# A change to a kernel

A Trainium2 kernel in Tile for eight cores. Each change is traced through the code before it is run; then its result is given, and at the end why.

## The inputs

From the reference program:

~~~python
kernel_name = 'mk_xattn_seq_d1_seqx_r4_ac4c1b'
_drawn_inputs = setup_float32
def setup_float32(seed: int=0):
    np.random.seed(seed)
    _w = jnp.asarray
    def _rec_inputs():
        import jax
        import jax.numpy as jnp
        _rk = jax.random.key(0)
        x = -0.0002928 + 1 * jax.random.normal(jax.random.fold_in(_rk, 1), (8, 256, 256), jnp.float32)
        _lenS = 256 - jax.random.randint(jax.random.fold_in(_rk, 7), (8,), 0, max(1, 256 // 4) + 1, jnp.int32)
        _lenS2 = 256 - jax.random.randint(jax.random.fold_in(_rk, 8), (8,), 0, max(1, 256 // 4) + 1, jnp.int32)
        _ctx_768P = jax.random.normal(jax.random.fold_in(_rk, 11), (8, 16, 192), jnp.float32)
        _ctx_768c = jax.random.dirichlet(jax.random.fold_in(_rk, 511), 0.3 * jnp.ones((16,), jnp.float32), (8, 256))
        _ctx_768t = jnp.einsum('bsk,bkd->bsd', _ctx_768c, _ctx_768P)
        _ctx_768t = _ctx_768t * jax.lax.rsqrt(jnp.mean(jnp.square(_ctx_768t)) + 1e-12) * 0.953939
        ctx_768 = 2.09791e-05 + 1.00001 * (_ctx_768t + 0.3 * jax.random.normal(jax.random.fold_in(_rk, 611), (8, 256, 192), jnp.float32))
        return (x, ctx_768)
    x, ctx_768 = _rec_inputs()
    def _L0_xattn_setup():
        import jax, jax.numpy as jnp
        import numpy as np
        D_Q, D_CTX, N_HEADS, HEAD_DIM = (256, 192, 16, 64)
        INNER = N_HEADS * HEAD_DIM
        EPS = 1e-05
        def _layernorm(x, gamma, beta):
            mu = jnp.mean(x, axis=-1, keepdims=True)
            var = jnp.var(x, axis=-1, keepdims=True)
            return (x - mu) * jax.lax.rsqrt(var + EPS) * gamma + beta
        key = jax.random.key(0)
        ks = jax.random.split(key, 8)
        B, NQ, NC = (4, 256, 256)
        s_q = 1.0 / np.sqrt(D_Q)
        s_c = 1.0 / np.sqrt(D_CTX)
        s_i = 1.0 / np.sqrt(INNER)
        return {'x': jax.random.normal(ks[0], (B, NQ, D_Q), jnp.float32), 'context': jax.random.normal(ks[1], (B, NC, D_CTX), jnp.float32), 'Wq': jax.random.normal(ks[2], (D_Q, INNER), jnp.float32) * s_q, 'Wk': jax.random.normal(ks[3], (D_CTX, INNER), jnp.float32) * s_c, 'Wv': jax.random.normal(ks[4], (D_CTX, INNER), jnp.float32) * s_c, 'Wo': jax.random.normal(ks[5], (INNER, D_Q), jnp.float32) * s_i, 'bo': jnp.zeros((D_Q,), jnp.float32), 'gamma': jnp.ones((D_Q,), jnp.float32), 'beta': jnp.zeros((D_Q,), jnp.float32)}
    _L0_xattn_all = _L0_xattn_setup()
    _L0_xattn_in = {k: v for k, v in _L0_xattn_all.items() if k in ('Wq', 'Wk', 'Wv', 'Wo', 'bo', 'gamma', 'beta')}
    del _L0_xattn_all
    return {'x': x, 'ctx_768': ctx_768, 'L0_xattn_Wq': _L0_xattn_in['Wq'], 'L0_xattn_Wk': _L0_xattn_in['Wk'], 'L0_xattn_Wv': _L0_xattn_in['Wv'], 'L0_xattn_Wo': _L0_xattn_in['Wo'], 'L0_xattn_bo': _L0_xattn_in['bo'], 'L0_xattn_gamma': _L0_xattn_in['gamma'], 'L0_xattn_beta': _L0_xattn_in['beta']}
def setup_float32(seed=0):
    import zlib
    import numpy as np
    out = dict(_drawn_inputs(seed))
    spreads = {'L0_xattn_bo': (0.0, 0.1), 'L0_xattn_gamma': (1.0, 0.2), 'L0_xattn_beta': (0.0, 0.309)}
    factors = {}
    for name, (base, spread) in spreads.items():
        noise = np.random.default_rng([zlib.crc32(name.encode()), seed]).standard_normal(out[name].shape)
        drawn = base * np.exp(spread * noise) if base else spread * noise
        out[name] = jnp.asarray(drawn.astype(out[name].dtype))
    for name, factor in factors.items():
        out[name] = (out[name] * factor).astype(out[name].dtype)
    return out
def setup_inputs():
    return {k: jnp.asarray(v).astype(jnp.bfloat16) for k, v in setup_float32(0).items()}
~~~

## The kernel

This version passes the check below.

~~~python
import concourse.bass as bass
import concourse.tile as tile
from concourse import mybir
from concourse.libnrt import PhysicalAddress, get_dma_mask_from_physical, logical_to_physical_core_id
BF = mybir.dt.bfloat16
F32 = mybir.dt.float32
ACT = mybir.ActivationFunctionType
ALU = mybir.AluOpType
ET = mybir.EngineType
SHIFT = 24.0
R_LO, R_HI = 1e-31, 1e27
def input_shard_spec():
    ax = ("core_a", "core_b", "hbm")
    return {"x": (ax, None, None), "ctx_768": (ax, None, None)}
def _target(arm, rank):
    phys = logical_to_physical_core_id(arm.logical - rank, arm.node_id_4)
    pa = PhysicalAddress.from_phys(phys, node_id=arm.node_id_4)
    return pa, get_dma_mask_from_physical(int(arm) % 128, phys)
def _groups(arm):
    base = arm.logical - arm.logical % 8
    root = logical_to_physical_core_id(base, arm.node_id_4)
    engines = {r: get_dma_mask_from_physical(logical_to_physical_core_id(base + r, arm.node_id_4), root).bit_count()
               for r in range(1, 8)}
    most = max(engines.values())
    near = {r: n for r, n in engines.items() if n == most}
    return [g for g in (near, {r: n for r, n in engines.items() if n != most}) if g]
def _runs(ranks):
    start = 0
    for i in range(1, len(ranks) + 1):
        if i == len(ranks) or ranks[i] != ranks[i - 1] + 1:
            yield slice(ranks[start], ranks[i - 1] + 1)
            start = i
def kernel(tc, ins, outs):
    nc = tc.nc
    x, ctx = ins["x"], ins["ctx_768"]
    wq, wk, wv, wo = (ins["L0_xattn_" + n] for n in ("Wq", "Wk", "Wv", "Wo"))
    bo, gamma, beta = (ins["L0_xattn_" + n] for n in ("bo", "gamma", "beta"))
    out = outs[0]
    with tc.sbuf_pool(name="sb", bufs=1) as sb, tc.psum_pool(name="psS", bufs=2) as psS, \
            tc.psum_pool(name="psm", bufs=4) as psm:
        ctx_sb = sb.tile([128, 2, 192], BF, name="ctx_sb")
        x_sb = sb.tile([128, 2, 256], BF, name="x_sb")
        gb = sb.tile([4, 128], BF, name="gb")
        bo_sb = sb.tile([128, 256], BF, name="bo_sb")
        wka = sb.tile([128, 1024], BF, name="wka")
        wkb = sb.tile([128, 2, 256], BF, name="wkb")
        wva = sb.tile([128, 1024], BF, name="wva")
        wvb = sb.tile([128, 1024], BF, name="wvb")
        wq_sb = sb.tile([128, 2, 1024], BF, name="wq_sb")
        wo_sb = sb.tile([128, 8, 256], BF, name="wo_sb")
        ident = sb.tile([128, 128], BF, name="ident")
        va = sb.tile([128, 2, 16, 65], BF, name="va")
        eps = sb.tile([128, 1], F32, name="eps")
        scr = sb.tile([128, 1], F32, name="scr")
        wz = sb.tile([128, 256], BF, name="wz")
        cTa = sb.tile([128, 256], BF, name="cTa")
        cTb = sb.tile([128, 256], BF, name="cTb")
        st = sb.tile([128, 2, 6], F32, name="st")
        mv = sb.tile([128, 2, 2], F32, name="mv")
        rstd = sb.tile([128, 2, 1], F32, name="rstd")
        xn = sb.tile([128, 2, 256], BF, name="xn")
        gbT = sb.tile([128, 4], F32, name="gbT")
        hT = [sb.tile([128, 256], BF, name=f"hT{k}") for k in range(2)]
        xb = sb.tile([128, 2, 256], F32, name="xb")
        KT = [sb.tile([128, 2, 256], BF, name=f"KT{g}") for g in range(4)]
        QT = [sb.tile([128, 2, 256], BF, name=f"QT{g}") for g in range(4)]
        PT = [sb.tile([128, 2, 2, 2, 128], BF, name=f"PT{u}") for u in range(8)]
        rall = sb.tile([128, 2, 16], F32, name="rall")
        O = [sb.tile([128, 256], BF, name=f"O{u}") for u in range(8)]
        OT = [sb.tile([128, 2, 128], BF, name=f"OT{u}") for u in range(8)]
        y = [sb.tile([128, 1, 256], BF, name=f"y{t}") for t in range(2)]
        y2 = sb.tile([128, 2, 256], BF, name="y2")
        gath2 = sb.tile([128, 8, 2, 256], BF, name="gath2")
        ge = sb.tile([128, 32], F32, name="ge")
        both = sb.tile([128, 32], F32, name="both")
        good = sb.tile([128, 2], BF, name="good")
        goods = sb.tile([128, 8, 2], BF, name="goods")
        ones = sb.tile([128, 1], BF, name="ones")
        total = sb.tile([1, 1], F32, name="total")
        flag = sb.tile([1, 1], mybir.dt.int32, name="flag")
        gath = [[sb.tile([128, 8, 1, 256], BF, name=f"gath{t}{n}") for n in range(2)] for t in range(2)]
        def warm(n):
            ps = psm.tile([128, 256], F32, name="pw", tag="m")
            for _ in range(n):
                nc.tensor.matmul(ps[:], lhsT=wz[:, 0:128], rhs=wz[:], start=True, stop=True)
        def copy(eng, dst, src):
            if eng is nc.scalar:
                nc.scalar.copy(dst, src)
            else:
                nc.vector.tensor_copy(dst, src)
        def proj_ka(h, ps, a):
            for m in range(2):
                c = (4 * h + 2 * a + m) * 128
                nc.tensor.matmul(ps[a][:, m, :], lhsT=wka[:, c:c + 128], rhs=cTa[:], start=m == 0, stop=False)
        def proj_kb(h, ps):
            for m in range(2):
                for a in range(2):
                    r = slice(a * 64, a * 64 + 64)
                    nc.tensor.matmul(ps[a][:, m, :], lhsT=wkb[r, h, m * 128:(m + 1) * 128], rhs=cTb[r, :],
                                     start=False, stop=m == 1)
        ps = {}
        def take(key, pool, shape, dtype=F32):
            tag = "S" if pool is psS else "m"
            ps[key] = pool.tile(shape, dtype, name="p" + "".join(map(str, key)), tag=tag)
            return ps[key]
        def kt(g, eng):
            copy(eng, KT[g][:], pk[g // 2][g % 2][:])
        def q_mm(g, pool):
            p = take(("q", g), pool, [128, 2, 256])
            for m in range(2):
                c = slice((2 * g + m) * 128, (2 * g + m + 1) * 128)
                for k in range(2):
                    nc.tensor.matmul(p[:, m, :], lhsT=wq_sb[:, k, c], rhs=hT[k][:], start=k == 0, stop=k == 1)
        def qt(g, eng):
            copy(eng, QT[g][:], ps["q", g][:])
        def va_mm(t, n):
            p = take(("v", t, n), psm, [128, 512])
            nc.tensor.matmul(p[:], lhsT=cTa[:, t * 128:(t + 1) * 128], rhs=wva[:, n * 512:(n + 1) * 512],
                             start=True, stop=False)
        def vb_mm(n):
            for t in range(2):
                r = slice(t * 64, t * 64 + 64)
                nc.tensor.matmul(ps["v", t, n][:], lhsT=cTb[r, t * 128:(t + 1) * 128],
                                 rhs=wvb[r, n * 512:(n + 1) * 512], start=False, stop=True)
        def v_sb(t, n, eng):
            copy(eng, va[:, t, 8 * n:8 * n + 8, 0:64], ps["v", t, n][:].rearrange("p (h d) -> p h d", d=64))
        def s_mm(u):
            it, g = divmod(u, 4)
            p = take(("s", u), psS, [128, 2, 2, 2, 128])
            for pp in range(2):
                for jt in range(2):
                    for par in range(2):
                        r = slice(par * 64, par * 64 + 64)
                        nc.tensor.matmul(p[:, par, pp, jt, :], lhsT=KT[g][r, pp, jt * 128:(jt + 1) * 128],
                                         rhs=QT[g][r, pp, it * 128:(it + 1) * 128], start=True, stop=True)
        def s_exp(u):
            nc.scalar.activation(PT[u][:], ps["s", u][:], ACT.Exp, bias=-SHIFT)
        def pv_mm(u, pool=psm, q=None):
            it, g = divmod(u, 4)
            heads = range(4) if q is None else range(2 * q, 2 * q + 2)
            p = take(("o", u, q), pool, [128, len(heads), 65])
            for i, h4 in enumerate(heads):
                pp, par = divmod(h4, 2)
                for jt in range(2):
                    nc.tensor.matmul(p[:, i, :], lhsT=PT[u][:, par, pp, jt, :], rhs=va[:, jt, 4 * g + h4, :],
                                     start=jt == 0, stop=jt == 1)
        def rows(u, q):
            it, g = divmod(u, 4)
            return rall[:, it, 4 * g:4 * g + 4] if q is None else rall[:, it, 4 * g + 2 * q:4 * g + 2 * q + 2]
        def recip(u, q=None):
            nc.vector.reciprocal(rows(u, q), ps["o", u, q][:, :, 64])
        def norm(u, q=None):
            o = O[u][:] if q is None else O[u][:, q * 128:(q + 1) * 128]
            o = o.rearrange("p (h d) -> p h d", d=64)
            nc.vector.tensor_tensor(o, ps["o", u, q][:, :, 0:64], rows(u, q).unsqueeze(2).to_broadcast(o.shape),
                                    op=ALU.mult)
        def ot_mm(u, pool=psm, q=None):
            halves = range(2) if q is None else [q]
            p = take(("t", u, q), pool, [128, len(halves), 128], BF)
            for i, h in enumerate(halves):
                nc.tensor.transpose(p[:, i, :], O[u][:, h * 128:(h + 1) * 128], ident[:])
        def ot_sb(u, eng, q=None):
            copy(eng, OT[u][:] if q is None else OT[u][:, q:q + 1, :], ps["t", u, q][:])
        def y_mm(u, q):
            it, g = divmod(u, 4)
            p = take(("y", it), psm, [128, 256]) if g == 0 and q == 0 else ps["y", it]
            nc.tensor.matmul(p[:], lhsT=OT[u][:, q, :], rhs=wo_sb[:, 2 * g + q, :],
                             start=g == 0 and q == 0, stop=g == 3 and q == 1)
        def y_add(it):
            nc.vector.tensor_tensor(y[it][:], ps["y", it][:].unsqueeze(1), xb[:, it:it + 1, :], op=ALU.add)
        V, A = nc.vector, nc.scalar
        H = slice(0, 512), slice(512, 1024)
        with tc.manual_schedule(engines={ET.PE, ET.Activation, ET.DVE, ET.SP, ET.Pool}):
            nc.sync.dma_start(out=ctx_sb[:], in_=ctx[0].rearrange("(p t) c -> p t c", t=2))
            nc.sync.dma_start(out=x_sb[:], in_=x[0].rearrange("(t p) c -> p t c", p=128))
            for h in H:
                nc.sync.dma_start(out=wka[:, h], in_=wk[0:128, h])
            nc.sync.dma_start(out=gb[0:2, :], in_=gamma[:].rearrange("(k p) -> k p", p=128))
            nc.sync.dma_start(out=gb[2:4, :], in_=beta[:].rearrange("(k p) -> k p", p=128))
            nc.sync.dma_start(out=wkb[:], in_=wk[128:192, :].rearrange("p (h a n) -> a p h n", h=2, a=2))
            nc.sync.dma_start(out=wq_sb[:, :, H[0]], in_=wq[:, H[0]].rearrange("(k p) n -> p k n", p=128))
            nc.sync.dma_start(out=wva[:], in_=wv[0:128, :])
            for a in range(2):
                nc.sync.dma_start(out=wvb[a * 64:(a + 1) * 64, :], in_=wv[128:192, :])
            nc.sync.dma_start(out=wq_sb[:, :, H[1]], in_=wq[:, H[1]].rearrange("(k p) n -> p k n", p=128))
            nc.sync.dma_start(out=wo_sb[:], in_=wo[:, :].rearrange("(k p) n -> p k n", p=128))
            nc.vector.memset(wz[:], 0.0)
            nc.vector.memset(eps[:], 1e-5)
            nc.vector.memset(ones[:], 1.0)
            nc.gpsimd.memset(ident[:], 0.0)
            nc.gpsimd.affine_select(out=ident[:], in_=ident[:], compare_op=ALU.not_equal, fill=1.0, base=0,
                                    pattern=[[-1, 128]], channel_multiplier=1)
            nc.gpsimd.memset(va[:, :, :, 64:65], 8.0)
            nc.gpsimd.dma_start(out=bo_sb[:], in_=bo[:].partition_broadcast(128))
            nc.scalar.preload_act_table_set("natural_log_exp_and_others")
            nc.scalar.activation(scr[:], eps[:], ACT.Ln)
            warm(9)
            cpa = psm.tile([128, 256], BF, name="cpa", tag="m")
            cpb = psm.tile([64, 256], BF, name="cpb", tag="m")
            for t in range(2):
                nc.tensor.transpose(cpa[:, t * 128:(t + 1) * 128], ctx_sb[:, t, 0:128], ident[:])
            for t in range(2):
                nc.tensor.transpose(cpb[:, t * 128:(t + 1) * 128], ctx_sb[:, t, 128:192], ident[:])
            nc.scalar.copy(cTa[:], cpa[:])
            for a in range(2):
                nc.scalar.copy(cTb[a * 64:(a + 1) * 64, :], cpb[:])
            warm(1)
            for t in range(2):
                nc.vector.bn_stats(st[:, t, :], x_sb[:, t, :])
            for t in range(2):
                nc.vector.bn_aggr(mv[:, t, :], st[:, t, :])
            nc.scalar.activation(rstd[:], mv[:, :, 1:2], ACT.Ln, bias=eps[:])
            nc.scalar.activation(rstd[:], rstd[:], ACT.Exp, scale=-0.5)
            for t in range(2):
                nc.vector.tensor_scalar(xn[:, t, :], x_sb[:, t, :], mv[:, t, 0:1], rstd[:, t, :],
                                        op0=ALU.subtract, op1=ALU.mult)
            pk = [[psm.tile([128, 2, 256], F32, name="pk", tag="m") for _ in range(2)] for _ in range(2)]
            proj_ka(0, pk[0], 0)
            proj_ka(0, pk[0], 1)
            proj_ka(1, pk[1], 0)
            gps = psS.tile([128, 4], BF, name="gps", tag="S")
            nc.tensor.transpose(gps[:], gb[:], ident[0:4, 0:4])
            nc.vector.tensor_copy(gbT[:], gps[:])
            proj_ka(1, pk[1], 1)
            hps = [psS.tile([128, 256], BF, name=f"hps{k}", tag="S") for k in range(2)]
            for t in range(2):
                for k in range(2):
                    nc.tensor.transpose(hps[k][:, t * 128:(t + 1) * 128], xn[:, t, k * 128:(k + 1) * 128], ident[:])
            nc.vector.tensor_scalar(hT[0][:], hps[0][:], gbT[:, 0:1], gbT[:, 2:3], op0=ALU.mult, op1=ALU.add)
            nc.scalar.activation(hT[1][:], hps[1][:], ACT.Identity, bias=gbT[:, 3:4], scale=gbT[:, 1:2])
            for t in range(2):
                nc.gpsimd.tensor_tensor(xb[:, t, :], x_sb[:, t, :], bo_sb[:], op=ALU.add)
            for h in range(2):
                proj_kb(h, pk[h])
            kt(1, A)
            kt(2, A)
            q_mm(0, psS)
            kt(0, V)
            q_mm(1, psS)
            va_mm(0, 0)
            kt(3, V)
            qt(0, A)
            qt(1, V)
            va_mm(1, 0)
            vb_mm(0)
            s_mm(0)
            s_mm(1)
            v_sb(1, 0, A)
            q_mm(2, psm)
            s_exp(0)
            va_mm(1, 1)
            s_exp(1)
            v_sb(0, 0, V)
            qt(2, V)
            q_mm(3, psm)
            qt(3, V)
            va_mm(0, 1)
            s_mm(2)
            vb_mm(1)
            v_sb(1, 1, V)
            v_sb(0, 1, V)
            s_mm(3)
            pv_mm(1)
            s_exp(2)
            pv_mm(0)
            s_mm(4)
            recip(1)
            recip(0)
            norm(1)
            s_exp(3)
            pv_mm(2)
            norm(0)
            s_mm(5)
            recip(2)
            s_exp(4)
            norm(2)
            ot_mm(1)
            ot_sb(1, V)
            pv_mm(3)
            recip(3)
            norm(3)
            pv_mm(4)
            recip(4)
            ot_mm(0)
            ot_sb(0, V)
            norm(4)
            ot_mm(2)
            s_exp(5)
            s_mm(6)
            ot_sb(2, A)
            s_exp(6)
            s_mm(7)
            ot_mm(3)
            ot_sb(3, V)
            s_exp(7)
            pv_mm(5)
            y_mm(0, 0)
            y_mm(0, 1)
            y_mm(1, 0)
            y_mm(1, 1)
            pv_mm(6)
            y_mm(2, 0)
            y_mm(2, 1)
            recip(5)
            norm(5)
            recip(6)
            y_mm(3, 0)
            y_mm(3, 1)
            ot_mm(4)
            ot_sb(4, A)
            pv_mm(7, psS, 0)
            pv_mm(7, psS, 1)
            norm(6)
            y_add(0)
            ot_mm(5)
            ot_sb(5, A)
            recip(7, 0)
            ot_mm(6)
            ot_sb(6, A)
            y_mm(4, 0)
            y_mm(4, 1)
            recip(7, 1)
            norm(7, 0)
            ot_mm(7, psm, 0)
            y_mm(5, 0)
            ot_sb(7, A, 0)
            norm(7, 1)
            ot_mm(7, psS, 1)
            ot_sb(7, V, 1)
            y_mm(5, 1)
            y_mm(6, 0)
            y_mm(6, 1)
            y_mm(7, 0)
            y_mm(7, 1)
            y_add(1)
        rflat = rall[:].rearrange("p t h -> p (t h)")
        nc.vector.tensor_scalar(ge[:], rflat, R_LO, None, op0=ALU.is_ge)
        nc.vector.scalar_tensor_tensor(both[:], rflat, R_HI, ge[:], op0=ALU.is_le, op1=ALU.mult)
        with nc.allow_low_precision("counts up to 32 are exact in bf16"):
            nc.vector.tensor_reduce(good[:, 0:1], both[:], axis=mybir.AxisListType.X, op=ALU.add)
        nc.vector.memset(good[:, 1:2], 0.0)
        def gather(cc, engines, store, sems, pieces):
            for arm in tc.SwitchCoreId(engines):
                rank = arm.logical % 8
                groups = _groups(arm) if len(sems[0]) > 1 else [{r: n for g in _groups(arm) for r, n in g.items()}]
                if rank == 0:
                    cc.wait_entry_barrier(synchronizes=[t[:] for p in pieces for t in p[2]])
                    for sem, (rows, y, gath) in zip(sems, pieces):
                        store.dma_start(out=out[0, rows, :].rearrange("(t p) d -> p t d", p=128), in_=y[:])
                        for s, src, ranks in zip(sem, gath, groups):
                            cc.wait_inc(s, sum(ranks.values()), acquire=[src[:]])
                            for run in _runs(sorted(ranks)):
                                for t in range(src.shape[2]):
                                    r = slice(rows.start + t * 128, rows.start + (t + 1) * 128)
                                    store.dma_start(out=out[run, r, :].rearrange("r p d -> p r d"), in_=src[:, run, t, :])
                else:
                    pa, mask = _target(arm, rank)
                    n = next(n for n, ranks in enumerate(groups) if rank in ranks)
                    for sem, (rows, y, gath) in zip(sems, pieces):
                        cc.remote_dma(gath[n][:, rank], y[:], remote_sem=sem[n],
                                      pid=pa.pnc, routing_id=pa.rid, dma_engine_mask=mask)
        everyone = [list(range(8))]
        pieces = [(slice(it * 128, (it + 1) * 128), y[it], gath[it]) for it in range(2)]
        with tc.collective(replica_groups=everyone, shared_outs=[t[:] for g in gath for t in g] + [goods[:]], sems=5) as cc:
            gather(cc, [ET.Pool, ET.SP], nc.sync, [cc.sems[0:2], cc.sems[2:4]], pieces)
            inc = cc.remote_dma_broadcast_einops(goods[:], good[:], remote_sem=cc.sems[4], repeat="R p f -> S p R f")
            cc.wait_inc(cc.sems[4], inc, acquire=[goods[:]])
        pg = psm.tile([1, 16], F32, name="pg", tag="m")
        nc.tensor.matmul(pg[:], lhsT=ones[:], rhs=goods[:].rearrange("p r f -> p (r f)"), start=True, stop=True)
        nc.vector.tensor_reduce(total[:], pg[:], axis=mybir.AxisListType.X, op=ALU.add)
        nc.vector.tensor_scalar(flag[:], total[:], 8.0 * 128 * 32, None, op0=ALU.not_equal)
        unsafe = nc.values_load(flag[0:1, 0:1], engines=(ET.PE, ET.Activation, ET.DVE, ET.Pool))
        with tc.If(unsafe != 0, preferred_fallthrough_block=False):
            for it in range(2):
                cols = slice(it * 128, (it + 1) * 128)
                py2 = psm.tile([128, 256], F32, name="py2", tag="m")
                for g in range(4):
                    for pp in range(2):
                        ps = psS.tile([128, 2, 512], F32, name="ps2", tag="S")
                        for par in range(2):
                            r = slice(par * 64, par * 64 + 64)
                            nc.tensor.matmul(ps[:, par, 0:256], lhsT=QT[g][r, pp, cols], rhs=KT[g][r, pp, :],
                                             start=True, stop=True)
                        nmax = sb.tile([128, 2], F32, name="nmax")
                        nc.vector.tensor_reduce(nmax[:], ps[:, :, 0:256], axis=mybir.AxisListType.X, op=ALU.max,
                                                negate=True)
                        P = sb.tile([128, 2, 256], BF, name="P")
                        for par in range(2):
                            nc.scalar.activation(P[:, par, :], ps[:, par, 0:256], ACT.Exp, bias=nmax[:, par:par + 1])
                        pT = psm.tile([128, 2, 2, 128], BF, name="pT", tag="m")
                        for par in range(2):
                            for jt in range(2):
                                nc.tensor.transpose(pT[:, par, jt, :], P[:, par, jt * 128:(jt + 1) * 128], ident[:])
                        PT2 = sb.tile([128, 2, 2, 128], BF, name="PT2")
                        nc.vector.tensor_copy(PT2[:], pT[:])
                        po = psm.tile([128, 2, 65], F32, name="po2", tag="m")
                        for par in range(2):
                            for jt in range(2):
                                nc.tensor.matmul(po[:, par, :], lhsT=PT2[:, par, jt, :],
                                                 rhs=va[:, jt, 4 * g + 2 * pp + par, :], start=jt == 0, stop=jt == 1)
                        rl = sb.tile([128, 2], F32, name="rl")
                        nc.vector.reciprocal(rl[:], po[:, :, 64])
                        Oh = sb.tile([128, 2, 64], BF, name="Oh")
                        nc.vector.tensor_tensor(Oh[:], po[:, :, 0:64], rl[:].unsqueeze(2).to_broadcast([128, 2, 64]),
                                                op=ALU.mult)
                        pt = psm.tile([128, 128], BF, name="pt2", tag="m")
                        nc.tensor.transpose(pt[:], Oh[:].rearrange("p h d -> p (h d)"), ident[:])
                        OT2 = sb.tile([128, 128], BF, name="OT2")
                        nc.vector.tensor_copy(OT2[:], pt[:])
                        nc.tensor.matmul(py2[:], lhsT=OT2[:], rhs=wo_sb[:, 2 * g + pp, :],
                                         start=g == 0 and pp == 0, stop=g == 3 and pp == 1)
                nc.vector.tensor_tensor(y2[:, it, :], py2[:], xb[:, it, :], op=ALU.add)
            with tc.collective(replica_groups=everyone, shared_outs=[gath2[:]], sems=1) as cc:
                gather(cc, [ET.Pool], nc.gpsimd, [cc.sems], [(slice(0, 256), y2, [gath2])])
~~~

## The check

Each version is built for the chip and then run in the instruction-level simulator with its race detector on. The run must end, and the outputs must be finite and agree with the reference within bounds. A version can fail by a data race, a semaphore race, a deadlock, NaN or inf, wrong values, a read of memory that it has not written, or a refusal by the build. The simulator fills memory that was never written with NaN and refuses most reads of bytes that still belong to an earlier tile. Tile gives a tile its slot at its first write; tiles of one tag take their slots in the order in which the code first writes them, while other ready work may be reordered; a deadlock over slots is found when the kernel is built. The race detector takes semaphore waits and drains, with what follows from them, as order. Queue order serves between TensorE's matmuls and transposes, except in the row-tile case below; on another engine it does not order a compute instruction's write after an earlier compute instruction's read, whatever the distance. It also counts as data races, when nothing orders them, two engines on one PSUM bank and 32-partition quadrant, reads included; two matmuls from different row tiles of one tiling mode into one bank and quadrant; and two Pool instructions in which different Q7 cores both read or both write the same 16 partitions, the cores being counted from each operand's start partition. A wait on an engine's compute instruction covers its earlier compute instructions. Most reads of SBUF or PSUM bytes last written under another tensor's name are refused, padding included.

## Change 1, to the kernel above

~~~diff
--- before.py
+++ after.py
@@ -36,8 +36,7 @@
     wq, wk, wv, wo = (ins["L0_xattn_" + n] for n in ("Wq", "Wk", "Wv", "Wo"))
     bo, gamma, beta = (ins["L0_xattn_" + n] for n in ("bo", "gamma", "beta"))
     out = outs[0]
-    with tc.sbuf_pool(name="sb", bufs=1) as sb, tc.psum_pool(name="psS", bufs=2) as psS, \
-            tc.psum_pool(name="psm", bufs=4) as psm:
+    with tc.sbuf_pool(name="sb", bufs=1) as sb, tc.psum_pool(name="psum", bufs=1) as psum:
         ctx_sb = sb.tile([128, 2, 192], BF, name="ctx_sb")
         x_sb = sb.tile([128, 2, 256], BF, name="x_sb")
         gb = sb.tile([4, 128], BF, name="gb")
@@ -79,8 +78,10 @@
         total = sb.tile([1, 1], F32, name="total")
         flag = sb.tile([1, 1], mybir.dt.int32, name="flag")
         gath = [[sb.tile([128, 8, 1, 256], BF, name=f"gath{t}{n}") for n in range(2)] for t in range(2)]
+        def bank(b, shape, dtype, name):
+            return psum.tile(shape, dtype, name=name, offset=2048 * b)
         def warm(n):
-            ps = psm.tile([128, 256], F32, name="pw", tag="m")
+            ps = bank(7, [128, 256], F32, "pw")
             for _ in range(n):
                 nc.tensor.matmul(ps[:], lhsT=wz[:, 0:128], rhs=wz[:], start=True, stop=True)
         def copy(eng, dst, src):
@@ -99,22 +100,22 @@
                     nc.tensor.matmul(ps[a][:, m, :], lhsT=wkb[r, h, m * 128:(m + 1) * 128], rhs=cTb[r, :],
                                      start=False, stop=m == 1)
         ps = {}
-        def take(key, pool, shape, dtype=F32):
-            tag = "S" if pool is psS else "m"
-            ps[key] = pool.tile(shape, dtype, name="p" + "".join(map(str, key)), tag=tag)
+        y_count = [0, 0]
+        def take(key, b, shape, dtype=F32):
+            ps[key] = bank(b, shape, dtype, "p" + "".join(map(str, key)))
             return ps[key]
         def kt(g, eng):
             copy(eng, KT[g][:], pk[g // 2][g % 2][:])
-        def q_mm(g, pool):
-            p = take(("q", g), pool, [128, 2, 256])
+        def q_mm(g, b):
+            p = take(("q", g), b, [128, 2, 256])
             for m in range(2):
                 c = slice((2 * g + m) * 128, (2 * g + m + 1) * 128)
                 for k in range(2):
                     nc.tensor.matmul(p[:, m, :], lhsT=wq_sb[:, k, c], rhs=hT[k][:], start=k == 0, stop=k == 1)
         def qt(g, eng):
             copy(eng, QT[g][:], ps["q", g][:])
-        def va_mm(t, n):
-            p = take(("v", t, n), psm, [128, 512])
+        def va_mm(t, n, b):
+            p = take(("v", t, n), b, [128, 512])
             nc.tensor.matmul(p[:], lhsT=cTa[:, t * 128:(t + 1) * 128], rhs=wva[:, n * 512:(n + 1) * 512],
                              start=True, stop=False)
         def vb_mm(n):
@@ -124,21 +125,23 @@
                                  rhs=wvb[r, n * 512:(n + 1) * 512], start=False, stop=True)
         def v_sb(t, n, eng):
             copy(eng, va[:, t, 8 * n:8 * n + 8, 0:64], ps["v", t, n][:].rearrange("p (h d) -> p h d", d=64))
-        def s_mm(u):
+        def s_mm(u, b, q=None):
             it, g = divmod(u, 4)
-            p = take(("s", u), psS, [128, 2, 2, 2, 128])
-            for pp in range(2):
+            pairs = range(2) if q is None else [q]
+            p = take(("s", u, q), b, [128, 2, len(pairs), 2, 128])
+            for i, pp in enumerate(pairs):
                 for jt in range(2):
                     for par in range(2):
                         r = slice(par * 64, par * 64 + 64)
-                        nc.tensor.matmul(p[:, par, pp, jt, :], lhsT=KT[g][r, pp, jt * 128:(jt + 1) * 128],
+                        nc.tensor.matmul(p[:, par, i, jt, :], lhsT=KT[g][r, pp, jt * 128:(jt + 1) * 128],
                                          rhs=QT[g][r, pp, it * 128:(it + 1) * 128], start=True, stop=True)
-        def s_exp(u):
-            nc.scalar.activation(PT[u][:], ps["s", u][:], ACT.Exp, bias=-SHIFT)
-        def pv_mm(u, pool=psm, q=None):
+        def s_exp(u, q=None):
+            P = PT[u][:] if q is None else PT[u][:, :, q:q + 1]
+            nc.scalar.activation(P, ps["s", u, q][:], ACT.Exp, bias=-SHIFT)
+        def pv_mm(u, b, q=None):
             it, g = divmod(u, 4)
             heads = range(4) if q is None else range(2 * q, 2 * q + 2)
-            p = take(("o", u, q), pool, [128, len(heads), 65])
+            p = take(("o", u, q), b, [128, len(heads), 65])
             for i, h4 in enumerate(heads):
                 pp, par = divmod(h4, 2)
                 for jt in range(2):
@@ -154,20 +157,24 @@
             o = o.rearrange("p (h d) -> p h d", d=64)
             nc.vector.tensor_tensor(o, ps["o", u, q][:, :, 0:64], rows(u, q).unsqueeze(2).to_broadcast(o.shape),
                                     op=ALU.mult)
-        def ot_mm(u, pool=psm, q=None):
+        def ot_mm(u, b, q=None):
             halves = range(2) if q is None else [q]
-            p = take(("t", u, q), pool, [128, len(halves), 128], BF)
+            p = take(("t", u, q), b, [128, len(halves), 128], BF)
             for i, h in enumerate(halves):
                 nc.tensor.transpose(p[:, i, :], O[u][:, h * 128:(h + 1) * 128], ident[:])
         def ot_sb(u, eng, q=None):
             copy(eng, OT[u][:] if q is None else OT[u][:, q:q + 1, :], ps["t", u, q][:])
-        def y_mm(u, q):
+        def y_mm(u, q, b):
             it, g = divmod(u, 4)
-            p = take(("y", it), psm, [128, 256]) if g == 0 and q == 0 else ps["y", it]
-            nc.tensor.matmul(p[:], lhsT=OT[u][:, q, :], rhs=wo_sb[:, 2 * g + q, :],
-                             start=g == 0 and q == 0, stop=g == 3 and q == 1)
+            n = y_count[it] = y_count[it] + 1
+            p = take(("y", it), b, [128, 256]) if n == 1 else ps["y", it]
+            nc.tensor.matmul(p[:], lhsT=OT[u][:, q, :], rhs=wo_sb[:, 2 * g + q, :], start=n == 1, stop=n == 8)
         def y_add(it):
             nc.vector.tensor_tensor(y[it][:], ps["y", it][:].unsqueeze(1), xb[:, it:it + 1, :], op=ALU.add)
+        def load_wvb(n):
+            src = wv[128:192, H[n]]
+            for a in range(2):
+                nc.sync.dma_start(out=wvb[a * 64:(a + 1) * 64, H[n]], in_=src)
         V, A = nc.vector, nc.scalar
         H = slice(0, 512), slice(512, 1024)
         with tc.manual_schedule(engines={ET.PE, ET.Activation, ET.DVE, ET.SP, ET.Pool}):
@@ -179,11 +186,15 @@
             nc.sync.dma_start(out=gb[2:4, :], in_=beta[:].rearrange("(k p) -> k p", p=128))
             nc.sync.dma_start(out=wkb[:], in_=wk[128:192, :].rearrange("p (h a n) -> a p h n", h=2, a=2))
             nc.sync.dma_start(out=wq_sb[:, :, H[0]], in_=wq[:, H[0]].rearrange("(k p) n -> p k n", p=128))
-            nc.sync.dma_start(out=wva[:], in_=wv[0:128, :])
-            for a in range(2):
-                nc.sync.dma_start(out=wvb[a * 64:(a + 1) * 64, :], in_=wv[128:192, :])
-            nc.sync.dma_start(out=wq_sb[:, :, H[1]], in_=wq[:, H[1]].rearrange("(k p) n -> p k n", p=128))
-            nc.sync.dma_start(out=wo_sb[:], in_=wo[:, :].rearrange("(k p) n -> p k n", p=128))
+            nc.sync.dma_start(out=wva[:, H[0]], in_=wv[0:128, H[0]])
+            nc.sync.dma_start(out=wva[:, H[1]], in_=wv[0:128, H[1]])
+            load_wvb(0)
+            load_wvb(1)
+            nc.sync.dma_start(out=wq_sb[:, :, 512:768], in_=wq[:, 512:768].rearrange("(k p) n -> p k n", p=128))
+            nc.sync.dma_start(out=wq_sb[:, :, 768:1024], in_=wq[:, 768:1024].rearrange("(k p) n -> p k n", p=128))
+            nc.sync.dma_start(out=wo_sb[:, 0:3], in_=wo[0:384, :].rearrange("(k p) n -> p k n", p=128))
+            nc.sync.dma_start(out=wo_sb[:, 3:6], in_=wo[384:768, :].rearrange("(k p) n -> p k n", p=128))
+            nc.sync.dma_start(out=wo_sb[:, 6:8], in_=wo[768:1024, :].rearrange("(k p) n -> p k n", p=128))
             nc.vector.memset(wz[:], 0.0)
             nc.vector.memset(eps[:], 1e-5)
             nc.vector.memset(ones[:], 1.0)
@@ -195,8 +206,8 @@
             nc.scalar.preload_act_table_set("natural_log_exp_and_others")
             nc.scalar.activation(scr[:], eps[:], ACT.Ln)
             warm(9)
-            cpa = psm.tile([128, 256], BF, name="cpa", tag="m")
-            cpb = psm.tile([64, 256], BF, name="cpb", tag="m")
+            cpa = bank(4, [128, 256], BF, "cpa")
+            cpb = bank(5, [64, 256], BF, "cpb")
             for t in range(2):
                 nc.tensor.transpose(cpa[:, t * 128:(t + 1) * 128], ctx_sb[:, t, 0:128], ident[:])
             for t in range(2):
@@ -214,15 +225,15 @@
             for t in range(2):
                 nc.vector.tensor_scalar(xn[:, t, :], x_sb[:, t, :], mv[:, t, 0:1], rstd[:, t, :],
                                         op0=ALU.subtract, op1=ALU.mult)
-            pk = [[psm.tile([128, 2, 256], F32, name="pk", tag="m") for _ in range(2)] for _ in range(2)]
+            pk = [[bank(2 * h + a, [128, 2, 256], F32, f"pk{h}{a}") for a in range(2)] for h in range(2)]
             proj_ka(0, pk[0], 0)
             proj_ka(0, pk[0], 1)
             proj_ka(1, pk[1], 0)
-            gps = psS.tile([128, 4], BF, name="gps", tag="S")
+            gps = bank(6, [128, 4], BF, "gps")
             nc.tensor.transpose(gps[:], gb[:], ident[0:4, 0:4])
             nc.vector.tensor_copy(gbT[:], gps[:])
             proj_ka(1, pk[1], 1)
-            hps = [psS.tile([128, 256], BF, name=f"hps{k}", tag="S") for k in range(2)]
+            hps = [bank(4 + k, [128, 256], BF, f"hps{k}") for k in range(2)]
             for t in range(2):
                 for k in range(2):
                     nc.tensor.transpose(hps[k][:, t * 128:(t + 1) * 128], xn[:, t, k * 128:(k + 1) * 128], ident[:])
@@ -232,106 +243,110 @@
                 nc.gpsimd.tensor_tensor(xb[:, t, :], x_sb[:, t, :], bo_sb[:], op=ALU.add)
             for h in range(2):
                 proj_kb(h, pk[h])
+            kt(0, V)
             kt(1, A)
             kt(2, A)
-            q_mm(0, psS)
-            kt(0, V)
-            q_mm(1, psS)
-            va_mm(0, 0)
             kt(3, V)
-            qt(0, A)
-            qt(1, V)
-            va_mm(1, 0)
+            va_mm(1, 0, 4)
+            q_mm(0, 5)
+            q_mm(1, 0)
+            va_mm(0, 0, 1)
+            qt(0, V)
             vb_mm(0)
-            s_mm(0)
-            s_mm(1)
-            v_sb(1, 0, A)
-            q_mm(2, psm)
-            s_exp(0)
-            va_mm(1, 1)
+            v_sb(0, 0, V)
+            qt(1, A)
+            s_mm(0, 5, 0)
+            s_exp(0, 0)
+            s_mm(4, 6)
+            s_exp(4)
+            s_mm(1, 2)
             s_exp(1)
-            v_sb(0, 0, V)
+            q_mm(3, 0)
+            v_sb(1, 0, V)
+            va_mm(0, 1, 1)
+            q_mm(2, 5)
+            qt(3, V)
+            va_mm(1, 1, 4)
+            s_mm(0, 0, 1)
             qt(2, V)
-            q_mm(3, psm)
-            qt(3, V)
-            va_mm(0, 1)
-            s_mm(2)
             vb_mm(1)
+            s_mm(3, 6)
             v_sb(1, 1, V)
+            s_mm(2, 2)
             v_sb(0, 1, V)
-            s_mm(3)
-            pv_mm(1)
+            pv_mm(1, 5)
+            recip(1)
+            s_exp(0, 1)
+            pv_mm(0, 0)
+            recip(0)
+            s_exp(3)
+            norm(1)
             s_exp(2)
-            pv_mm(0)
-            s_mm(4)
-            recip(1)
-            recip(0)
-            norm(1)
-            s_exp(3)
-            pv_mm(2)
+            pv_mm(4, 4)
+            recip(4)
             norm(0)
-            s_mm(5)
+            norm(4)
+            s_mm(5, 6)
+            pv_mm(3, 1)
+            ot_mm(1, 5)
+            pv_mm(2, 2)
+            s_mm(7, 0, 1)
+            ot_sb(1, V)
+            s_mm(7, 3, 0)
+            recip(3)
+            s_mm(6, 4)
+            s_exp(5)
             recip(2)
-            s_exp(4)
+            ot_mm(0, 6)
+            norm(3)
+            s_exp(7, 1)
+            y_mm(1, 1, 7)
             norm(2)
-            ot_mm(1)
-            ot_sb(1, V)
-            pv_mm(3)
-            recip(3)
-            norm(3)
-            pv_mm(4)
-            recip(4)
-            ot_mm(0)
+            ot_mm(3, 1)
             ot_sb(0, V)
-            norm(4)
-            ot_mm(2)
-            s_exp(5)
-            s_mm(6)
+            ot_sb(3, V)
+            pv_mm(7, 0, 1)
+            pv_mm(5, 2)
+            s_exp(6)
+            ot_mm(2, 6)
+            y_mm(1, 0, 7)
+            recip(7, 1)
+            ot_mm(4, 1)
+            y_mm(3, 0, 7)
+            recip(5)
+            y_mm(0, 1, 7)
+            pv_mm(6, 4)
+            norm(7, 1)
+            ot_mm(7, 0, 1)
+            s_exp(7, 0)
+            pv_mm(7, 3, 0)
+            y_mm(0, 0, 7)
+            y_mm(3, 1, 7)
             ot_sb(2, A)
-            s_exp(6)
-            s_mm(7)
-            ot_mm(3)
-            ot_sb(3, V)
-            s_exp(7)
-            pv_mm(5)
-            y_mm(0, 0)
-            y_mm(0, 1)
-            y_mm(1, 0)
-            y_mm(1, 1)
-            pv_mm(6)
-            y_mm(2, 0)
-            y_mm(2, 1)
-            recip(5)
+            y_mm(2, 0, 7)
+            ot_sb(7, A, 1)
             norm(5)
+            ot_sb(4, V)
+            y_mm(2, 1, 7)
+            ot_mm(5, 2)
+            ot_sb(5, A)
             recip(6)
-            y_mm(3, 0)
-            y_mm(3, 1)
-            ot_mm(4)
-            ot_sb(4, A)
-            pv_mm(7, psS, 0)
-            pv_mm(7, psS, 1)
+            y_mm(4, 0, 5)
+            recip(7, 0)
             norm(6)
+            ot_mm(6, 4)
+            norm(7, 0)
+            ot_mm(7, 6, 0)
+            y_mm(4, 1, 5)
             y_add(0)
-            ot_mm(5)
-            ot_sb(5, A)
-            recip(7, 0)
-            ot_mm(6)
-            ot_sb(6, A)
-            y_mm(4, 0)
-            y_mm(4, 1)
-            recip(7, 1)
-            norm(7, 0)
-            ot_mm(7, psm, 0)
-            y_mm(5, 0)
+            y_mm(7, 1, 5)
+            y_mm(5, 1, 5)
+            y_mm(5, 0, 5)
+            ot_sb(6, V)
+            y_mm(6, 0, 5)
+            y_mm(6, 1, 5)
             ot_sb(7, A, 0)
-            norm(7, 1)
-            ot_mm(7, psS, 1)
-            ot_sb(7, V, 1)
-            y_mm(5, 1)
-            y_mm(6, 0)
-            y_mm(6, 1)
-            y_mm(7, 0)
-            y_mm(7, 1)
+            y_mm(7, 0, 5)
             y_add(1)
         rflat = rall[:].rearrange("p t h -> p (t h)")
         nc.vector.tensor_scalar(ge[:], rflat, R_LO, None, op0=ALU.is_ge)
@@ -365,7 +380,7 @@
             gather(cc, [ET.Pool, ET.SP], nc.sync, [cc.sems[0:2], cc.sems[2:4]], pieces)
             inc = cc.remote_dma_broadcast_einops(goods[:], good[:], remote_sem=cc.sems[4], repeat="R p f -> S p R f")
             cc.wait_inc(cc.sems[4], inc, acquire=[goods[:]])
-        pg = psm.tile([1, 16], F32, name="pg", tag="m")
+        pg = bank(5, [1, 16], F32, "pg")
         nc.tensor.matmul(pg[:], lhsT=ones[:], rhs=goods[:].rearrange("p r f -> p (r f)"), start=True, stop=True)
         nc.vector.tensor_reduce(total[:], pg[:], axis=mybir.AxisListType.X, op=ALU.add)
         nc.vector.tensor_scalar(flag[:], total[:], 8.0 * 128 * 32, None, op0=ALU.not_equal)
@@ -373,10 +388,10 @@
         with tc.If(unsafe != 0, preferred_fallthrough_block=False):
             for it in range(2):
                 cols = slice(it * 128, (it + 1) * 128)
-                py2 = psm.tile([128, 256], F32, name="py2", tag="m")
+                py2 = bank(7, [128, 256], F32, "py2")
                 for g in range(4):
                     for pp in range(2):
-                        ps = psS.tile([128, 2, 512], F32, name="ps2", tag="S")
+                        ps = bank(2 * pp, [128, 2, 512], F32, "ps2")
                         for par in range(2):
                             r = slice(par * 64, par * 64 + 64)
                             nc.tensor.matmul(ps[:, par, 0:256], lhsT=QT[g][r, pp, cols], rhs=KT[g][r, pp, :],
@@ -387,26 +402,26 @@
                         P = sb.tile([128, 2, 256], BF, name="P")
                         for par in range(2):
                             nc.scalar.activation(P[:, par, :], ps[:, par, 0:256], ACT.Exp, bias=nmax[:, par:par + 1])
-                        pT = psm.tile([128, 2, 2, 128], BF, name="pT", tag="m")
+                        pT = bank(4, [128, 2, 2, 128], BF, "pT")
                         for par in range(2):
                             for jt in range(2):
                                 nc.tensor.transpose(pT[:, par, jt, :], P[:, par, jt * 128:(jt + 1) * 128], ident[:])
                         PT2 = sb.tile([128, 2, 2, 128], BF, name="PT2")
                         nc.vector.tensor_copy(PT2[:], pT[:])
-                        po = psm.tile([128, 2, 65], F32, name="po2", tag="m")
+                        po2 = bank(5, [128, 2, 65], F32, "po2")
                         for par in range(2):
                             for jt in range(2):
-                                nc.tensor.matmul(po[:, par, :], lhsT=PT2[:, par, jt, :],
+                                nc.tensor.matmul(po2[:, par, :], lhsT=PT2[:, par, jt, :],
                                                  rhs=va[:, jt, 4 * g + 2 * pp + par, :], start=jt == 0, stop=jt == 1)
                         rl = sb.tile([128, 2], F32, name="rl")
-                        nc.vector.reciprocal(rl[:], po[:, :, 64])
+                        nc.vector.reciprocal(rl[:], po2[:, :, 64])
                         Oh = sb.tile([128, 2, 64], BF, name="Oh")
-                        nc.vector.tensor_tensor(Oh[:], po[:, :, 0:64], rl[:].unsqueeze(2).to_broadcast([128, 2, 64]),
+                        nc.vector.tensor_tensor(Oh[:], po2[:, :, 0:64], rl[:].unsqueeze(2).to_broadcast([128, 2, 64]),
                                                 op=ALU.mult)
-                        pt = psm.tile([128, 128], BF, name="pt2", tag="m")
-                        nc.tensor.transpose(pt[:], Oh[:].rearrange("p h d -> p (h d)"), ident[:])
+                        pt2 = bank(6, [128, 128], BF, "pt2")
+                        nc.tensor.transpose(pt2[:], Oh[:].rearrange("p h d -> p (h d)"), ident[:])
                         OT2 = sb.tile([128, 128], BF, name="OT2")
-                        nc.vector.tensor_copy(OT2[:], pt[:])
+                        nc.vector.tensor_copy(OT2[:], pt2[:])
                         nc.tensor.matmul(py2[:], lhsT=OT2[:], rhs=wo_sb[:, 2 * g + pp, :],
                                          start=g == 0 and pp == 0, stop=g == 3 and pp == 1)
                 nc.vector.tensor_tensor(y2[:, it, :], py2[:], xb[:, it, :], op=ALU.add)
~~~

### Trace

1. Hunks in order.
 - Pools: `psS` (bufs=2) and `psm` (bufs=4) become one pool `psum`. `bank(b, ...)` pins each tile at `2048 * b`.
 - `warm` uses bank 7; `take` now receives a bank number.
 - `q_mm`, `va_mm`, `pv_mm`, `ot_mm` take a bank.
 - `s_mm` and `s_exp` gain `q`: a half tile `[128, 2, len(pairs), 2, 128]`.
 - `y_mm` uses `y_count` for start and stop.
 - Loads of `wva`, `wvb`, `wq_sb`, `wo_sb` are split.
 - cpa, cpb, pk, gps and hps are pinned to banks 4, 5, 0-3, 6 and 4-5.
 - The main schedule is rewritten with banks; `pg` goes to bank 5; the fallback uses banks 7, 0/2, 4, 5, 6.

2. Loads. `wva` halves cover columns 0-511 and 512-1023. `load_wvb(0)` and `load_wvb(1)` fill both partition halves of both column halves. `wq_sb` gets 0-511, 512-767, 768-1023. `wo_sb` gets slots 0-2, 3-5, 6-7 from rows 0-383, 384-767, 768-1023. `H` is bound before `load_wvb` is called. Every byte is written under its own name before use.

3. Does any pinned tile begin before its predecessor's last read is written in the code? That could deadlock the fixed schedule. Opening banks: 7 pw; 4 and 5 cpa/cpb, read by the scalar copies before hps; 0-3 pk; 6 gps, read into `gbT`.
 - Bank 0: pk00, `kt(0, V)`; q1, `qt(1, A)`; q3, `qt(3, V)`; s(0,1), `s_exp(0, 1)`; o0, `norm(0)`; s(7,1), `s_exp(7, 1)`; o(7,1), `norm(7, 1)`; t(7,1), `ot_sb(7, A, 1)`.
 - Bank 1: pk01, `kt(1, A)`; v00; v01; o3, `norm(3)`; t3, `ot_sb(3, V)`; t4.
 - Banks 2-3: pk1x; s1; s2, `s_exp(2)`; then o2, o5, t5 in bank 2 and s(7,0), o(7,0) in bank 3.
 - Bank 4: hps0; v10; v11; o4, `norm(4)`; s6 over 4-5; o6; t6.
 - Bank 5: hps1; q0; s(0,0), `s_exp(0, 0)`; q2; o1; t1, `ot_sb(1, V)`; s6, `s_exp(6)`; y1; pg.
 - Banks 6-7: s4; s3; s5, `s_exp(5)`; then t0, t2, t(7,0) in 6 and y0 in 7.
 Each successor's first write stands after the last read in program order, so no cycle shows. How the builder tracks an explicit `offset` is not printed.

4. Does `y_mm` accumulate properly? Calls for it=0 are (1,1), (1,0), (3,0), (0,1), (0,0), (3,1), (2,0), (2,1): eight, start on the first and stop on the eighth. For it=1: (4,0), (4,1), (7,1), (5,1), (5,0), (6,0), (6,1), (7,0), again eight. Each OT half is copied earlier: `ot_sb(1, V)` before (1,1), `ot_sb(2, A)` before (2,0), `ot_sb(7, A, 0)` before (7,0). Sums are complete.

5. Half-tile data flow. `s_exp(0, 0)` and `s_exp(0, 1)` together write all of `PT[0]` before `pv_mm(0, 0)`. For u=7, `s_exp(7, 1)` precedes `pv_mm(7, 0, 1)`, and `s_exp(7, 0)` precedes `pv_mm(7, 3, 0)`. Source and destination have the same shape [128, 2, 1, 2, 128]. Indices close.

6. Where do the halves of `par` land in PSUM? For a full tile, the `par` step is 2*2*128 = 512 fp32 = 2048 bytes, one bank. In `s_mm(4, 6)`, par 0 writes bank 6 and par 1 writes bank 7. For q given, `len(pairs)` is 1 and the `par` step is 1*2*128 = 256 fp32 = 1024 bytes. In `s_mm(0, 5, 0)` the four outputs are:
 - jt 0, par 0: bank 5, bytes 0-511, operand rows 0-63.
 - jt 0, par 1: bank 5, bytes 1024-1535, operand rows 64-127.
 - jt 1, par 0: bytes 512-1023, rows 0-63.
 - jt 1, par 1: bytes 1536-2047, rows 64-127.
 All four sit in bank 5 and cover all 128 output partitions, hence all quadrants.

7. Are rows 0-63 and 64-127 different row tiles? The operands are `KT[g][r, ...]` and `QT[g][r, ...]` with `r = slice(par * 64, par * 64 + 64)`, K=64. The Trainium skill's TensorE page says the row position follows the operands' start partition, so these are row tiles 0 and 64 of one tiling mode. Its PSUM page states that different row tiles cannot access one PSUM bank at the same time, that software must synchronise them, and that such writes into one bank and quadrant raise a collision. Disjoint columns do not help.

8. Does anything order the neighbours? The loop is jt outside, par inside, so successive matmuls alternate row tiles. No reader stands between them and `s_exp(0, 0)` comes after all four. Between two TensorE instructions Tile gives queue order only, which does not suffice across row tiles. By the same arithmetic `s_mm(0, 0, 1)` fills bank 0, `s_mm(7, 0, 1)` bank 0 and `s_mm(7, 3, 0)` bank 3. The question of step 6 therefore ends in an unordered pair, four times over.

9. The other row-tiled places. `proj_kb` writes `ps[a]` with row half a: banks 2h and 2h+1, apart. `vb_mm(0)` writes v00 in bank 1 from rows 0-63 and v10 in bank 4 from rows 64-127; `vb_mm(1)` does likewise. The fallback's `[128, 2, 512]` keeps par 0 and par 1 in separate banks. Only the half form of `s_mm` loses the separation.

10. Fallback reuse: ps2 at banks 0-1 or 2-3, pT in 4, po2 in 5, pt2 in 6, py2 in 7. They are disjoint, and each is read before its next use in loop order. `pg` in bank 5 follows `y_add(1)`.

11. Weighing. Bank lifetimes, the accumulation counts and the loads hold. The conflict in `s_mm(0, 5, 0)` does not depend on data or timing of other engines and is met early in the run. A refusal over the `offset` argument or repeated names is the remaining doubt, without printed support. The forecast is a data race on PSUM bank 5 between the par 0 and par 1 score matmuls.

Verdict before the run: it fails with a data race (chance of passing: 5 in 100).

### Result

The version failed with a data race.

~~~text
concourse.bass_interp.WorkerRaceCondition: Worker process crashed during simulation: 1 (exit code 1), 2 (exit code 1), 3 (exit code 1), 4 (exit code 1), 5 (exit code 1), 6 (exit code 1), 7 (exit code 1), 8 (exit code 1)
Worker 1 raised bass_rust.PsumBankConflict: PSUM bank conflict (core 0): PE WRITE(ps00_290) and the earlier PE WRITE(ps00_290) both use PSUM bank 5, partitions 0-31, and nothing orders them: the earlier instruction is PE instruction #96 and engine PE is only synchronized with PE instructions through #80. PSUM collision: two Tensor Engine matmuls from different row tiles (stationary operands at SBUF partitions 0 and 64, tiling mode 64x128) write the same PSUM bank quadrant (partitions 0-127 and 0-127) without ordering. The PE array runs different row tiles of one tiling mode concurrently; on tr [cut]
Prior Instruction I-291 :  PE Matmult wait:S[DVE_88]>=15 out=[dt.float32@ps00_290_set:[[512, 128], [1, 128]]] in=[dt.bfloat16@QT0_129_set:[[512, 64], [1, 128]], dt.bfloat16@KT0_125_set:[[512, 64], [1, 128]]] start_tensor_calc=True stop_tensor_calc=True tile_size=(64, 128) tile_position=(0, 0) ldweights=False  layer=timed_kernel
Current Instruction I-292 :  PE Matmult out=[dt.float32@ps00_290_set+256:[[512, 128], [1, 128]]] in=[dt.bfloat16@QT0_129_set+32768:[[512, 64], [1, 128]], dt.bfloat16@KT0_125_set+32768:[[512, 64], [1, 128]]] start_tensor_calc=True stop_tensor_calc=True tile_size=(64, 128) tile_position=(64, 0) ldweights=False  layer=timed_kernel
Prior Instruction Traceback:
File "kernel.py", line 258, in kernel
s_mm(0, 5, 0)
File "kernel.py", line 136, in s_mm
nc.tensor.matmul(p[:, par, i, jt, :], lhsT=KT[g][r, pp, jt * 128:(jt + 1) * 128],
~~~

## Trying a fix

Steps 6 to 8 already found this: the message's I-291 and I-292 are the `s_mm(0, 5, 0)` matmuls at tile positions (0, 0) and (64, 0), both in bank 5, the second at element 256. PE is synchronized only through #80, the earlier write is #96.

~~~diff
--- before.py
+++ after.py
@@ -128,14 +128,14 @@
         def s_mm(u, b, q=None):
             it, g = divmod(u, 4)
-            pairs = range(2) if q is None else [q]
-            p = take(("s", u, q), b, [128, 2, len(pairs), 2, 128])
-            for i, pp in enumerate(pairs):
+            pars = range(2) if q is None else [q]
+            p = take(("s", u, q), b, [128, len(pars), 2, 2, 128])
+            for pp in range(2):
                 for jt in range(2):
-                    for par in range(2):
+                    for i, par in enumerate(pars):
                         r = slice(par * 64, par * 64 + 64)
-                        nc.tensor.matmul(p[:, par, i, jt, :], lhsT=KT[g][r, pp, jt * 128:(jt + 1) * 128],
+                        nc.tensor.matmul(p[:, i, pp, jt, :], lhsT=KT[g][r, pp, jt * 128:(jt + 1) * 128],
                                          rhs=QT[g][r, pp, it * 128:(it + 1) * 128], start=True, stop=True)
         def s_exp(u, q=None):
-            P = PT[u][:] if q is None else PT[u][:, :, q:q + 1]
+            P = PT[u][:] if q is None else PT[u][:, q:q + 1]
             nc.scalar.activation(P, ps["s", u, q][:], ACT.Exp, bias=-SHIFT)
         def pv_mm(u, b, q=None):
@@ -301,4 +301,5 @@
             norm(3)
             s_exp(7, 1)
+            s_exp(7, 0)
             y_mm(1, 1, 7)
             norm(2)
@@ -319,5 +320,4 @@
             norm(7, 1)
             ot_mm(7, 0, 1)
-            s_exp(7, 0)
             pv_mm(7, 3, 0)
             y_mm(0, 0, 7)
~~~

Each half score tile now holds one `par`, four 512-byte blocks in one bank, all from one row tile; the same cure reaches the halves in banks 0 and 3. `pv_mm(7, 0, 1)` now needs both halves of `PT[7]`, so `s_exp(7, 0)` is written before it, after its own `s_mm(7, 3, 0)`. In bank 3, `s_exp(2)` separates the row tiles. A fault later than PE #96 may remain hidden, but the recounted lifetimes show none. Chance of passing: 86 in 100.

The patched version passed the check.

The patched version passes, and with it the half tiles in banks 0 and 3, which no run tested apart; it was not run on a chip. The patch cures the fault by layout and adds no wait between the row tiles. It gives up the split by head pair of the scores and exponentials of u=0 and u=7, and splits them by `par` instead: `pv_mm(7, 0, 1)` now needs both `s_exp(7, 1)` and `s_exp(7, 0)`, and the latter now precedes `s_exp(6)`. The code shows no other place to mend.

## Why change 1 failed

The deciding rule is in the Trainium skill's PSUM page: different row tiles may not write one bank and quadrant at once, and software must keep them apart. By the check's rule queue order between the matmuls does not do that. Before the change the shape `[128, 2, 2, 2, 128]` protected the same loop, with a `par` step of one whole bank.

The hazard is real on a chip: that page measured error 1004 for such writes at four or more fp32 columns, and these write 128. This kernel was not run on a chip.

The trace in hindsight. The forecast was right, and steps 6 to 8 decided it. Step 3 left open how the builder treats `offset`, and step 11 kept a refusal as a doubt; the build reached simulation, so it did not refuse, and the patched version still places its tiles by bank number and passes. The other three half calls, `s_mm(0, 0, 1)`, `s_mm(7, 0, 1)` and `s_mm(7, 3, 0)`, shared the layout, but the failing run stopped before any report on them; the patch changed all four together.

To carry over. When the shape of a PSUM tile that is written by matmuls from different row tiles changes, recompute the byte step of the row-tile index. Then check that no two row tiles of one tiling mode write the same bank and quadrant, unless a wait or an explicit drain orders the two writes.
